# A change to a kernel

A Trainium2 kernel in raw Bass. Each change is traced through the code before it is run; then its result is given, and at the end why.

## The kernel

This version passes the check below. Parts that the changes do not touch are left out, as marked.

~~~python
from contextlib import ExitStack
import concourse.bass as bass
from concourse import mybir
ALU = mybir.AluOpType
ACT = mybir.ActivationFunctionType
F32 = mybir.dt.float32
F32R = mybir.dt.float32r
I32 = mybir.dt.int32
P = 128
BANK = 512
STEPS = 5
EPS = 1e-5
NEG_BIG = 9000000000000000.0
SLOTS = 11264
Z, R, H = 0, 1, 2
def gat_ggnn_kernel(nc, x, adj, a, in_W, in_b, out_W, out_b, r_W, r_b, z_W, z_b, h_W, h_b,
                    o1_W, o1_b, o2_W, o2_b, out):
    N, DIM = x.shape
    assert DIM == 2 * P and N % 2 == 0
    NT = -(-N // P)
    LAST = N - (NT - 1) * P
    rows = [P] * (NT - 1) + [LAST]
    FT = NT - 1
    G3 = 3 * DIM
    TPC = BANK // P
    starts = list(range(0, N, BANK))
    chunks = [(c0, min(BANK, N - c0)) for c0 in starts]
    NC = len(chunks)
    LC = NC - 1
# ... lines 30 to 33 left out
    x1_dram = nc.dram_tensor("x1_scratch", (N, DIM), F32).ap()
    ctx = ExitStack()
    with ctx:
        base = -(-nc.sbuf_base // 32) * 32
        def place(name, shape, dtype, offset):
            words = 1
            for n in shape[1:]:
                words *= n
            offset += offset % 8
            assert base + offset + 4 * words <= nc.sbuf_usable_end, (name, offset)
            return nc.alloc_sbuf_tensor_at(name, shape, dtype, offset=base + offset, align_bytes=8), \
                offset + 4 * words
        A_rows, at = place("A_rows", [P, NT, N], F32R, 0)
        cols_at = at
        A_cols, at = place("A_cols", [P, NT, N], F32R, at)
        ident, at = place("ident", [P, P], F32, at)
        beta, at = place("beta", [P, 2, 6], F32, at)
        gate_b, at = place("gate_b", [P, 6], F32, at)
        arena = at
        W_hi, at = place("W_hi", [P, 6, G3], F32R, arena)
        W_lo, at = place("W_lo", [P, 6, G3], F32R, at)
        nodes_at = at
        S_hi, lo_at = place("S_hi", [P, NT, DIM], F32R, nodes_at)
        S_lo, at = place("S_lo", [P, NT, DIM], F32R, lo_at)
        ST, at = place("ST", [P, 2, N], F32, at)
        uv_at = at
        UV_hi, at = place("UV_hi", [P, 4, BANK], F32R, at)
        UV_lo, at = place("UV_lo", [P, 4, BANK], F32R, at)
        SC_hi, at = place("SC_hi", [P, 2, BANK], F32R, at)
        SC_lo, at = place("SC_lo", [P, 2, BANK], F32R, at)
        tmp, at = place("tmp", [P, BANK], F32, at)
        degree_at = at
        DEG, at = place("DEG", [P, 2, N], F32, at)
        A_int, at = place("A_int", [P, 2, N], I32, arena)
        scores, at = place("scores", [P, 2, N], F32, at)
        leaky, at = place("leaky", [P, 1, N], F32, at)
        b_row, at = place("b_row", [P, N], F32, at)
        A_sum, at = place("A_sum", [P, N], F32, nodes_at + 2 * NT * DIM * 4)
        PT, at = place("PT", [P, 2, NT, P], F32, nodes_at)
        h, at = place("h", [P, NT, DIM], F32, lo_at)
        product, at = place("product", [P, NT, DIM], F32, nodes_at)
        W_f32, at = place("W_f32", [P, 6, G3], F32, uv_at)
        X, at = place("X", [P, NT, DIM], F32, at)
        assert at <= degree_at + 4 * N
        at = nodes_at + 2 * NT * DIM * 4 + 4 * N
        stats, at = place("stats", [P, NT, 6], F32, at)
        mean_var, at = place("mean_var", [P, NT, 2], F32, at)
        std, at = place("std", [P, NT], F32, at)
        rstd, at = place("rstd", [P, NT], F32, at)
        newton, at = place("newton", [P, NT], F32, at)
        a_col, at = place("a_col", [P, NT], F32, at)
        b_col, at = place("b_col", [P, NT], F32, at)
        row_max, at = place("row_max", [P, NT], F32, at)
        neg_max, at = place("neg_max", [P, NT], F32, at)
        row_sum, at = place("row_sum", [P, NT], F32, at)
        inv_sum, at = place("inv_sum", [P, NT], F32, at)
        ones, at = place("ones", [P, P], F32R, at)
        assert at <= uv_at
        gate_nat, at = place("gate_nat", [P, 3, 2, G3], F32, cols_at)
        gate_T, at = place("gate_T", [P, 4, G3], F32, at)
        msg_nat, at = place("msg_nat", [P, 2, 2, DIM], F32, at)
        msg_bias, at = place("msg_bias", [P, 2, 2], F32, at)
        a_bc, at = place("a_bc", [P, 2, DIM], F32, at)
        assert at <= 2 * cols_at
        o_nat, at = place("o_nat", [P, 2, 2, DIM], F32, 0)
        o_T, at = place("o_T", [P, 2, 2, DIM], F32, at)
        o1_bias, at = place("o1_bias", [P, 2], F32, at)
        o2_bias, at = place("o2_bias", [P, DIM], F32, at)
        x1_back, at = place("x1_back", [P, NT, DIM], F32, at)
        result, at = place("result", [P, NT, DIM], F32, at)
        assert at <= cols_at
        YT, at = place("YT", [P, 2, N], F32, cols_at)
        def f32(ap):
            return ap.bitcast(F32)
        uvp = ctx.enter_context(nc.psum_tensor("uvp", [P, 4, BANK], F32))
        gp = ctx.enter_context(nc.psum_tensor("gp", [P, 4, BANK], F32))
        def sem(name):
            return ctx.enter_context(nc.semaphore(name))
        a_in, msg_in, bias_in = sem("a_in"), sem("msg_in"), sem("bias_in")
        x_in = [sem(f"x_in{q}") for q in range(NC)]
        gate_in = [sem(f"gate_in{g}") for g in range(3)]
        adj_in = [sem("adj_in_even"), sem("adj_in_odd")]
        x1_out, o_in, x1_in, result_out = sem("x1_out"), sem("o_in"), sem("x1_in"), sem("result_out")
        ident_ready = sem("ident_ready")
        var_ready, std_ready = sem("var_ready"), sem("std_ready")
        b_ready, b_full, b_copied, a_ready = sem("b_ready"), sem("b_full"), sem("b_copied"), sem("a_ready")
        wt_full, wt_copied = sem("wt_full"), sem("wt_copied")
        fused_full, fused_copied = sem("fused_full"), sem("fused_copied")
        beta_full, beta_ready = sem("beta_full"), sem("beta_ready")
        converted, summed = sem("converted"), sem("summed")
        at_full, at_copied = sem("at_full"), sem("at_copied")
        leaky_ready, score_ready, prob_ready = sem("leaky_ready"), sem("score_ready"), sem("prob_ready")
        pt_full, pt_copied = sem("pt_full"), sem("pt_copied")
        att_full, x1_ready = sem("att_full"), sem("x1_ready")
        w_hi_ready, w_ready = sem("w_hi_ready"), sem("w_ready")
        ln2_ready, ln2_T_full, st_ready = (sem(n) for n in
                                                        ("ln2_ready", "ln2_T_full", "st_ready"))
        degree_full, degree_ready = sem("degree_full"), sem("degree_ready")
# ... lines 132 to 138 left out
        t_full, t_hi, t_ready = sem("t_full"), sem("t_hi"), sem("t_ready")
# ... lines 140 to 142 left out
        pool_done = sem("pool_done")
        ln2_banks = [uvp[:, 0, :], uvp[:, 1, :], uvp[:, 2, :], uvp[:, 3, :], gp[:, 3, :], uvp[:, 0, :]]
        fills = [list(range(q, min(q + TPC, NT))) for q in range(0, NT, TPC)]
        NF = len(fills)
        block = ctx.enter_context(nc.Block())
        @block.sync
        def _(sp):
            for q in range(NC):
                t0, t1 = chunk_tiles[q][0], min(chunk_tiles[q][-1] + 1, FT)
                sp.dma_start(X[:, t0:t1, :],
                             x[t0 * P:t1 * P, :].rearrange("(t p) d -> p t d", p=P)).then_inc(x_in[q], 16)
            sp.dma_start(X[0:LAST, FT, :], x[FT * P:N, :]).then_inc(x_in[LC], 16)
            sp.dma_start(a_bc[:, :, :].rearrange("p k d -> p (k d)"),
                         a.rearrange("k o -> o k").to_broadcast([P, 2 * DIM])).then_inc(a_in, 16)
            for g, w in ((Z, z_W), (R, r_W), (H, h_W)):
                sp.dma_start(gate_nat[:, g, :, :], w.rearrange("(c p) k -> p c k", p=P)).then_inc(gate_in[g], 16)
            for k, w in enumerate((in_W, out_W)):
                sp.dma_start(msg_nat[:, k, :, :], w.rearrange("(c p) k -> p c k", p=P)).then_inc(msg_in, 16)
            with nc.allow_non_contiguous_dma(reason="256 biases, one to a partition"):
                for k, b in enumerate((in_b, out_b)):
                    sp.dma_start(msg_bias[:, k, :], b.rearrange("(c p) -> p c", p=P)).then_inc(bias_in, 16)
                for g, b in ((Z, z_b), (R, r_b), (H, h_b)):
                    sp.dma_start(gate_b[:, 2 * g:2 * g + 2], b.rearrange("(c p) -> p c", p=P)).then_inc(bias_in, 16)
            for t in range(NT):
                if t >= 2:
                    sp.wait_ge(converted, t - 1)
                sp.dma_start(A_int[0:rows[t], t % 2, :],
                             adj[t * P:t * P + rows[t], :]).then_inc(adj_in[t % 2], 16)
            for t in range(NT):
                sp.wait_ge(x1_ready, t + 1)
                sp.dma_start(x1_dram[t * P:t * P + rows[t], :], X[0:rows[t], t, :]).then_inc(x1_out, 16)
            sp.wait_ge(uv_full, 4 * NC * STEPS)
            for k, w in enumerate((o1_W, o2_W)):
                sp.dma_start(o_nat[:, k, :, :], w.rearrange("(c p) k -> p c k", p=P)).then_inc(o_in, 16)
            with nc.allow_non_contiguous_dma(reason="256 biases, one to a partition"):
                sp.dma_start(o1_bias[:, :], o1_b.rearrange("(c p) -> p c", p=P)).then_inc(o_in, 16)
            sp.dma_start(o2_bias[:, :], o2_b.rearrange("(o m) -> o m", o=1).to_broadcast([P, DIM])).then_inc(x1_in, 16)
            sp.dma_start(x1_back[:, 0:FT, :], x1_dram[0:FT * P, :].rearrange("(t p) d -> p t d", p=P)).then_inc(x1_in, 16)
            sp.dma_start(x1_back[0:LAST, FT, :], x1_dram[FT * P:N, :]).then_inc(x1_in, 16)
            n = 0
            for t in range(0, NT, 2):
                n += 1
                sp.wait_ge(result_ready, min(t + 2, NT))
                if t + 1 < FT:
                    sp.dma_start(out[t * P:(t + 2) * P, :].rearrange("(t p) d -> p t d", p=P),
                                 result[:, t:t + 2, :]).then_inc(result_out, 16)
                else:
                    sp.dma_start(out[t * P:t * P + rows[t], :], result[0:rows[t], t, :]).then_inc(result_out, 16)
                    if t + 1 < NT:
                        n += 1
                        sp.dma_start(out[FT * P:N, :], result[0:LAST, FT, :]).then_inc(result_out, 16)
            sp.wait_ge(result_out, 16 * n)
            sp.wait_ge(x1_out, 16 * NT)
        @block.gpsimd
        def _(pool):
            pool.memset(ident[:, :], 0.0).then_inc(pool_done, 1)
            pool.wait_ge(pool_done, 1)
            pool.affine_select(out=ident[:, :], in_=ident[:, :], compare_op=ALU.not_equal, fill=1.0,
                               base=0, pattern=[[-1, P]], channel_multiplier=1).then_inc(ident_ready, 1)
            pool.memset(f32(ones[:, :]), 1.0).then_inc(ident_ready, 1)
            for t in range(NT):
                p = rows[t]
                pool.wait_ge(converted, t + 1)
                src = f32(A_rows[0:p, t, :])
                if t == 0:
                    pool.tensor_copy(A_sum[0:p, :], src).then_inc(summed, 1)
                else:
                    pool.wait_ge(summed, t)
                    pool.tensor_tensor(A_sum[0:p, :], A_sum[0:p, :], src, ALU.add).then_inc(summed, 1)
        @block.scalar
        def _(act):
            act.wait_ge(var_ready, 1)
            act.activation(std[:, :], mean_var[:, :, 1], ACT.Sqrt).then_inc(std_ready, 1)
            for f in range(9):
# ... lines 217 to 219 left out
                kk = 2 * pair if pair < 2 else 4
                act.activation(dst[:, kk:kk + 2, g * DIM:(g + 1) * DIM],
                               gp[:, f % 4, :].rearrange("p (k m) -> p k m", k=2), ACT.Copy).then_inc(wt_copied, 1)
            for q, tiles in enumerate(fills):
                n = min(N, (tiles[-1] + 1) * P) - tiles[0] * P
                act.wait_ge(b_full, q + 1)
                act.activation(b_row[:, tiles[0] * P:tiles[0] * P + n], uvp[:, q, 0:n], ACT.Copy).then_inc(b_copied, 1)
            for kt in range(4):
                act.wait_ge(fused_full, 2 * kt + 1)
                act.activation(W_f32[:, kt, 0:BANK], uvp[:, kt, :], ACT.Copy).then_inc(fused_copied, 1)
                act.wait_ge(fused_full, 2 * kt + 2)
                act.activation(W_f32[:, kt, BANK:G3], gp[:, kt, 0:G3 - BANK], ACT.Copy).then_inc(fused_copied, 1)
            act.wait_ge(beta_full, 1)
            act.activation(beta[:, :, :].rearrange("p k m -> p (k m)"), uvp[:, 3, 0:12], ACT.Copy).then_inc(beta_ready, 1)
            def columns(t):
                p = rows[t]
                for q, tiles in enumerate(fills):
                    act.wait_ge(at_full, NF * t + q + 1)
                    full = [k for k in tiles if k < FT]
                    last = act.activation(A_cols[:, full[0]:full[-1] + 1, t * P:t * P + p],
                                          gp[:, q, 0:len(full) * P].rearrange("p (k i) -> p k i", i=P)[:, :, 0:p],
                                          ACT.Copy)
                    if FT in tiles:
                        last = act.activation(A_cols[0:LAST, FT, t * P:t * P + p],
                                              gp[0:LAST, q, (FT - tiles[0]) * P:(FT - tiles[0]) * P + p],
                                              ACT.Copy)
                    last.then_inc(at_copied, 1)
            def leaky_scores(t):
                if t >= 1:
                    act.wait_ge(score_ready, t)
                act.activation(leaky[0:rows[t], 0, :], b_row[0:rows[t], :], ACT.Identity,
                               bias=a_col[0:rows[t], t:t + 1]).then_inc(leaky_ready, 1)
            act.wait_ge(b_copied, NF)
            act.wait_ge(a_ready, 1)
            leaky_scores(0)
            columns(0)
            columns(1)
            for t in range(NT):
# ... lines 258 to 286 left out
            for c, (c0, n) in enumerate(chunks):
                act.wait_ge(degree_full, c + 1)
                act.activation(DEG[:, 1, c0:c0 + n], gp[:, c, 0:n], ACT.Copy).then_inc(degree_ready, 1)
            act.wait_ge(degree_full, 2 * NC)
            for f in range(2 * NC):
                c, m = divmod(f, 2)
                c0, n = chunks[c]
                bank = ln2_banks[f][:, 0:n]
                act.wait_ge(ln2_T_full, f + 1)
                act.activation(ST[:, m, c0:c0 + n], bank, ACT.Relu).then_inc(st_ready, 1)
            act.wait_ge(w_ready, 3)
            act.wait_ge(x1_out, 16 * NT)
            for c, (c0, n) in enumerate(chunks):
                act.activation(DEG[:, 0, c0:c0 + n], gp[:, c, 0:n], ACT.Copy).then_inc(degree_ready, 1)
            with act.Fori(0, STEPS) as step:
# ... lines 302 to 338 left out
        def _(dve):
            chain = [0]
            def then(instruction):
                chain[0] += 1
                instruction.then_inc(dve_done, 1)
                dve.wait_ge(dve_done, chain[0])
            def statistics(tiles):
                for t in tiles:
                    last = dve.bn_stats(stats[0:rows[t], t, :], X[0:rows[t], t, :])
                then(last)
                for t in tiles:
                    last = dve.bn_aggr(mean_var[0:rows[t], t, :], stats[0:rows[t], t, :])
                return last
            def reciprocal_deviation(turn):
                dve.tensor_scalar(mean_var[:, :, 1], mean_var[:, :, 1], EPS, None, ALU.add).then_inc(var_ready, 1)
                dve.wait_ge(std_ready, turn)
                then(dve.reciprocal(rstd[:, :], std[:, :]))
                then(dve.tensor_tensor(newton[:, :], rstd[:, :], rstd[:, :], ALU.mult))
                then(dve.tensor_tensor(newton[:, :], newton[:, :], mean_var[:, :, 1], ALU.mult))
                then(dve.tensor_scalar(newton[:, :], newton[:, :], -0.5, 1.5, ALU.mult, ALU.add))
                then(dve.tensor_tensor(rstd[:, :], rstd[:, :], newton[:, :], ALU.mult))
            def normalise(t):
                p = rows[t]
                return dve.tensor_scalar(h[0:p, t, :], X[0:p, t, :], mean_var[0:p, t, 0:1], rstd[0:p, t:t + 1],
                                         ALU.subtract, ALU.mult)
            then(dve.memset(mean_var[:, :, :], 1.0))
            for q, tiles in enumerate(chunk_tiles):
                dve.wait_ge(x_in[q], 32 if q == LC else 16)
                last = statistics(tiles)
            then(last)
            reciprocal_deviation(1)
            for t in range(NT):
                last = normalise(t)
            then(last)
            dve.tensor_scalar(h[:, 0:FT, :], h[:, 0:FT, :], 0.0, None, ALU.max)
            then(dve.tensor_scalar(h[0:LAST, FT, :], h[0:LAST, FT, :], 0.0, None, ALU.max))
            def convert(t):
                p = rows[t]
                dve.wait_ge(adj_in[t % 2], 16 * (t // 2 + 1))
                dve.tensor_copy(A_rows[0:p, t, :], A_int[0:p, t % 2, :]).then_inc(converted, 1)
            dve.wait_ge(a_in, 16)
            for half, col, ready in ((1, b_col, b_ready), (0, a_col, a_ready)):
                for t in range(NT):
                    p = rows[t]
                    last = dve.tensor_tensor_reduce(product[0:p, t, :], h[0:p, t, :], a_bc[0:p, half, :], 1.0, 0.0,
                                                    ALU.mult, ALU.add, col[0:p, t:t + 1])
                last.then_inc(ready, 1)
                dve.wait_ge(ready, 1)
            convert(0)
            convert(1)
            def score(t):
                p = rows[t]
                s = scores[0:p, t % 2, :]
                dve.wait_ge(converted, t + 1)
                if t >= 2:
                    dve.wait_ge(pt_full, NF * (t - 1))
                then(dve.tensor_scalar(s, f32(A_rows[0:p, t, :]), 0.0, NEG_BIG, ALU.is_le, ALU.mult))
                dve.wait_ge(leaky_ready, t + 1)
                then(dve.scalar_tensor_tensor(leaky[0:p, 0, :], leaky[0:p, 0, :], 0.01, leaky[0:p, 0, :],
                                              ALU.mult, ALU.max))
                then(dve.tensor_tensor_reduce(s, leaky[0:p, 0, :], s, 1.0, -3.0e38,
                                              ALU.subtract, ALU.max, row_max[0:p, t:t + 1]))
                dve.tensor_scalar(neg_max[0:p, t:t + 1], row_max[0:p, t:t + 1], -1.0, None,
                                  ALU.mult).then_inc(score_ready, 1)
            def residual(t):
                p = rows[t]
                bank = uvp[0:p, 3, 0:DIM] if t % 2 == 0 else gp[0:p, 3, 0:DIM]
                dve.wait_ge(prob_ready, t + 1)
                then(dve.reciprocal(inv_sum[0:p, t:t + 1], row_sum[0:p, t:t + 1]))
                dve.wait_ge(att_full, t + 1)
                last = dve.scalar_tensor_tensor(X[0:p, t, :], bank, inv_sum[0:p, t:t + 1], X[0:p, t, :],
                                                ALU.mult, ALU.add)
                last.then_inc(x1_ready, 1)
                dve.wait_ge(x1_ready, t + 1)
                return statistics([t])
            score(0)
            for t in range(NT):
                if t + 2 < NT:
                    convert(t + 2)
                if t + 1 < NT:
                    score(t + 1)
                if t >= 1:
                    residual(t - 1)
            then(residual(NT - 1))
            reciprocal_deviation(2)
            dve.wait_ge(att_full, NT)
            for t in range(NT):
                last = normalise(t)
            then(last)
            early = len(early_tiles)
            dve.tensor_scalar(S_hi[:, 0:early, :], h[:, 0:early, :], 0.0, None, ALU.max).then_inc(ln2_ready, 1)
            for g in range(3):
                cols = slice(g * DIM, (g + 1) * DIM)
                dve.wait_ge(w_hi_ready, g + 1)
                dve.tensor_tensor(W_lo[:, :, cols], W_f32[:, :, cols], f32(W_hi[:, :, cols]),
                                  ALU.subtract).then_inc(w_ready, 1)
            dve.wait_ge(ln2_T_full, 2 * NC)
            dve.wait_ge(ln2_ready, 1)
            dve.scalar_tensor_tensor(S_lo[:, 0:early, :], h[:, 0:early, :], 0.0, f32(S_hi[:, 0:early, :]),
                                     ALU.max, ALU.subtract).then_inc(t_ready, 1)
            dve.wait_ge(w_ready, 3)
            dve.wait_ge(x1_out, 16 * NT)
            dve.wait_ge(st_ready, 2 * NC)
# ... lines 442 to 521 left out
        def _(pe):
            pe.wait_ge(ident_ready, 2)
            for f in range(9):
# ... lines 525 to 529 left out
                for kk in range(2):
                    for m in range(2):
                        k0 = (2 * pair + kk) * P
                        last = pe.transpose(gp[:, f % 4, kk * DIM + m * P:kk * DIM + (m + 1) * P],
                                            gate_nat[:, g, m, k0:k0 + P], ident[:, :])
                last.then_inc(wt_full, 1)
            pe.wait_ge(b_ready, 1)
            for q, tiles in enumerate(fills):
                for t in tiles:
                    p = rows[t]
                    last = pe.matmul(uvp[:, q, (t - tiles[0]) * P:(t - tiles[0]) * P + p],
                                     b_col[0:p, t:t + 1].to_broadcast([p, P]), ident[0:p, 0:p],
                                     start=True, stop=True)
                last.then_inc(b_full, 1)
            pe.wait_ge(msg_in, 32)
            pe.wait_ge(wt_copied, 9)
            pe.wait_ge(b_copied, NF)
            for kt in range(4):
                k, half = divmod(kt, 2)
                for bank, c0, n in ((uvp, 0, BANK), (gp, BANK, G3 - BANK)):
                    for tt in range(2):
                        last = pe.matmul(bank[:, kt, 0:n], msg_nat[:, k, tt, half * P:(half + 1) * P],
                                         gate_T[:, 2 * k + tt, c0:c0 + n], start=(tt == 0), stop=(tt == 1))
                    last.then_inc(fused_full, 1)
            pe.wait_ge(bias_in, 16 * 5)
            pe.wait_ge(fused_copied, 8)
            for k in range(2):
                for mt in range(6):
                    for tt in range(2):
                        last = pe.matmul(uvp[:, 3, 6 * k + mt:6 * k + mt + 1],
                                         gate_T[:, 2 * k + tt, mt * P:(mt + 1) * P],
                                         msg_bias[:, k, tt:tt + 1], start=(tt == 0), stop=(tt == 1))
            last.then_inc(beta_full, 1)
            pe.wait_ge(beta_ready, 1)
            def transpose_adjacency(t):
                p = rows[t]
                pe.wait_ge(converted, t + 1)
                for q, tiles in enumerate(fills):
                    if t >= 1:
                        pe.wait_ge(at_copied, NF * (t - 1) + q + 1)
                    for k in tiles:
                        last = pe.transpose(gp[0:rows[k], q, (k - tiles[0]) * P:(k - tiles[0]) * P + p],
                                            f32(A_rows[0:p, t, k * P:k * P + rows[k]]), ident[0:p, 0:p])
                    last.then_inc(at_full, 1)
            transpose_adjacency(0)
            transpose_adjacency(1)
            for t in range(NT):
                p = rows[t]
                pe.wait_ge(prob_ready, t + 1)
                for q, tiles in enumerate(fills):
                    if t >= 1:
                        pe.wait_ge(pt_copied, NF * (t - 1) + q + 1)
                    for k in tiles:
                        last = pe.transpose(uvp[0:rows[k], q, (k - tiles[0]) * P:(k - tiles[0]) * P + p],
                                            scores[0:p, t % 2, k * P:k * P + rows[k]], ident[0:p, 0:p])
                    last.then_inc(pt_full, 1)
                if t + 2 < NT:
                    transpose_adjacency(t + 2)
                if t >= 2:
                    pe.wait_ge(x1_ready, t - 1)
                bank = uvp[0:p, 3, 0:DIM] if t % 2 == 0 else gp[0:p, 3, 0:DIM]
                for k in range(NT):
                    if k % TPC == 0:
                        pe.wait_ge(pt_copied, NF * t + k // TPC + 1)
# ... lines 594 to 597 left out
            for c, (c0, n) in enumerate(chunks):
                for t in range(NT):
                    last = pe.matmul(gp[:, c, 0:n], ones[0:rows[t], :], A_cols[0:rows[t], t, c0:c0 + n],
                                     start=(t == 0), stop=(t == NT - 1))
                last.then_inc(degree_full, 1)
            pe.wait_ge(summed, NT)
            for c, (c0, n) in enumerate(chunks):
                pe.wait_ge(degree_ready, c + 1)
                pe.matmul(gp[:, c, 0:n], f32(ones[:, :]), A_sum[:, c0:c0 + n],
                          start=True, stop=True).then_inc(degree_full, 1)
            pe.wait_ge(ln2_ready, 1)
            for f in range(2 * NC):
                c, m = divmod(f, 2)
# ... lines 611 to 615 left out
                for t in chunk_tiles[c]:
                    p = rows[t]
                    i0 = t * P - chunks[c][0]
                    last = pe.transpose(bank[:, i0:i0 + p], h[0:p, t, m * P:(m + 1) * P], ident[0:p, 0:p])
                last.then_inc(ln2_T_full, 1)
            pe.wait_ge(st_ready, 2 * NC)
            with pe.Fori(0, STEPS) as step:
                def propagate(b, c, tiles, first, final):
                    c0, n = chunks[c]
                    m = b % 2
                    A = A_cols if b < 2 else A_rows
# ... lines 627 to 634 left out
                def transpose_state(bank, tiles, column=0):
                    for i, t in enumerate(tiles):
                        p = rows[t]
                        for m in range(2):
                            ins = pe.transpose(bank[0:p, i * DIM + m * P:i * DIM + (m + 1) * P],
                                               ST[:, m, t * P:t * P + p], ident[:, :])
                    ins.then_inc(t_full, 1)
                def gate(bank, n, g, m, operands, first, final):
                    cols = slice(g * DIM + m * P, g * DIM + (m + 1) * P)
# ... lines 644 to 690 left out
            for k in range(2):
                for c in range(2):
                    for m in range(2):
                        last = pe.transpose(uvp[:, k, c * DIM + m * P:c * DIM + (m + 1) * P],
                                            o_nat[:, k, m, c * P:(c + 1) * P], ident[:, :])
                last.then_inc(oT_full, 1)
            pe.wait_ge(oT_copied, 2)
            pe.wait_ge(updated, 6 * STEPS + 1)
# ... lines 699 to 716 left out
_INS = ['x', 'adj', 'L0_gnn_a', 'L1_gnn_in_W', 'L1_gnn_in_b', 'L1_gnn_out_W', 'L1_gnn_out_b', 'L1_gnn_r_W',
        'L1_gnn_r_b', 'L1_gnn_z_W', 'L1_gnn_z_b', 'L1_gnn_h_W', 'L1_gnn_h_b', 'L1_gnn_o1_W', 'L1_gnn_o1_b',
        'L1_gnn_o2_W', 'L1_gnn_o2_b']
def kernel(**inputs):
    import numpy as _np
    import concourse.bacc as _bacc
    from concourse import mybir as _mybir
    from concourse.bass_utils import run_bass_kernel_spmd as _run
    nc = _bacc.Bacc("TRN2", target_bir_lowering=False, num_devices=1, dynamic_dma_scratch_size=256)
    arrays, args = {}, []
    for name in _INS:
        a = _np.ascontiguousarray(inputs[name])
        arrays[f"in_{name}_dram"] = a
        args.append(nc.dram_tensor(f"in_{name}_dram", a.shape, _mybir.dt.from_np(a.dtype), kind="ExternalInput").ap())
    args.append(nc.dram_tensor("out_0_dram", inputs['x'].shape, _mybir.dt.float32, kind="ExternalOutput").ap())
# ... lines 732 to 735 left out
~~~

## The check

Each version is built for the chip and then run in the instruction-level simulator with its race detector on. The run must end, and the outputs must be finite and agree with the reference within bounds. A version can fail by a data race, a semaphore race, a deadlock, NaN or inf, wrong values, a read of memory that it has not written, or a refusal by the build. The simulator fills memory that was never written with NaN and refuses most reads of bytes that still belong to an earlier tile. The race detector takes semaphore waits and drains, with what follows from them, as order. Queue order serves between TensorE's matmuls and transposes, except in the row-tile case below; on another engine it does not order a compute instruction's write after an earlier compute instruction's read, whatever the distance. It also counts as data races, when nothing orders them, two engines on one PSUM bank and 32-partition quadrant, reads included; two matmuls from different row tiles of one tiling mode into one bank and quadrant; and two Pool instructions in which different Q7 cores both read or both write the same 16 partitions, the cores being counted from each operand's start partition. A wait on an engine's compute instruction covers its earlier compute instructions. Most reads of SBUF or PSUM bytes last written under another tensor's name are refused, padding included.

## Change 1, to the kernel above

~~~diff
--- before.py
+++ after.py
@@ -46,7 +46,7 @@
         A_rows, at = place("A_rows", [P, NT, N], F32R, 0)
         cols_at = at
         A_cols, at = place("A_cols", [P, NT, N], F32R, at)
-        ident, at = place("ident", [P, P], F32, at)
+        ident_r, at = place("ident_r", [P, P], F32R, at)
         beta, at = place("beta", [P, 2, 6], F32, at)
         gate_b, at = place("gate_b", [P, 6], F32, at)
         arena = at
@@ -64,11 +64,10 @@
         tmp, at = place("tmp", [P, BANK], F32, at)
         degree_at = at
         DEG, at = place("DEG", [P, 2, N], F32, at)
-        A_int, at = place("A_int", [P, 2, N], I32, arena)
-        scores, at = place("scores", [P, 2, N], F32, at)
+        scores, at = place("scores", [P, 2, N], F32, arena)
         leaky, at = place("leaky", [P, 1, N], F32, at)
         b_row, at = place("b_row", [P, N], F32, at)
-        A_sum, at = place("A_sum", [P, N], F32, nodes_at + 2 * NT * DIM * 4)
+        A_sum, at = place("A_sum", [P, N], F32, at)
         PT, at = place("PT", [P, 2, NT, P], F32, nodes_at)
         h, at = place("h", [P, NT, DIM], F32, lo_at)
         product, at = place("product", [P, NT, DIM], F32, nodes_at)
@@ -92,7 +91,8 @@
         gate_nat, at = place("gate_nat", [P, 3, 2, G3], F32, cols_at)
         gate_T, at = place("gate_T", [P, 4, G3], F32, at)
         msg_nat, at = place("msg_nat", [P, 2, 2, DIM], F32, at)
-        msg_bias, at = place("msg_bias", [P, 2, 2], F32, at)
+        msg_bias, at = place("msg_bias", [P, 2, DIM], F32, at)
+        bias_product, at = place("bias_product", [P, 12, DIM], F32, at)
         a_bc, at = place("a_bc", [P, 2, DIM], F32, at)
         assert at <= 2 * cols_at
         o_nat, at = place("o_nat", [P, 2, 2, DIM], F32, 0)
@@ -105,22 +105,22 @@
         YT, at = place("YT", [P, 2, N], F32, cols_at)
         def f32(ap):
             return ap.bitcast(F32)
+        ident = f32(ident_r[:, :])
         uvp = ctx.enter_context(nc.psum_tensor("uvp", [P, 4, BANK], F32))
         gp = ctx.enter_context(nc.psum_tensor("gp", [P, 4, BANK], F32))
         def sem(name):
             return ctx.enter_context(nc.semaphore(name))
-        a_in, msg_in, bias_in = sem("a_in"), sem("msg_in"), sem("bias_in")
+        a_in, msg_in, bias_in, gate_b_in = sem("a_in"), sem("msg_in"), sem("bias_in"), sem("gate_b_in")
         x_in = [sem(f"x_in{q}") for q in range(NC)]
         gate_in = [sem(f"gate_in{g}") for g in range(3)]
-        adj_in = [sem("adj_in_even"), sem("adj_in_odd")]
+        adj_in = [sem(f"adj_in{t}") for t in range(NT)]
         x1_out, o_in, x1_in, result_out = sem("x1_out"), sem("o_in"), sem("x1_in"), sem("result_out")
         ident_ready = sem("ident_ready")
         var_ready, std_ready = sem("var_ready"), sem("std_ready")
         b_ready, b_full, b_copied, a_ready = sem("b_ready"), sem("b_full"), sem("b_copied"), sem("a_ready")
         wt_full, wt_copied = sem("wt_full"), sem("wt_copied")
         fused_full, fused_copied = sem("fused_full"), sem("fused_copied")
-        beta_full, beta_ready = sem("beta_full"), sem("beta_ready")
-        converted, summed = sem("converted"), sem("summed")
+        beta_ready, h_ready, summed = sem("beta_ready"), sem("h_ready"), sem("summed")
         at_full, at_copied = sem("at_full"), sem("at_copied")
         leaky_ready, score_ready, prob_ready = sem("leaky_ready"), sem("score_ready"), sem("prob_ready")
         pt_full, pt_copied = sem("pt_full"), sem("pt_copied")
@@ -147,27 +147,25 @@
         block = ctx.enter_context(nc.Block())
         @block.sync
         def _(sp):
+            gates = ((Z, z_W, z_b), (R, r_W, r_b), (H, h_W, h_b))
             for q in range(NC):
                 t0, t1 = chunk_tiles[q][0], min(chunk_tiles[q][-1] + 1, FT)
                 sp.dma_start(X[:, t0:t1, :],
                              x[t0 * P:t1 * P, :].rearrange("(t p) d -> p t d", p=P)).then_inc(x_in[q], 16)
-            sp.dma_start(X[0:LAST, FT, :], x[FT * P:N, :]).then_inc(x_in[LC], 16)
-            sp.dma_start(a_bc[:, :, :].rearrange("p k d -> p (k d)"),
-                         a.rearrange("k o -> o k").to_broadcast([P, 2 * DIM])).then_inc(a_in, 16)
-            for g, w in ((Z, z_W), (R, r_W), (H, h_W)):
+                if q == 0:
+                    sp.dma_start(a_bc[:, :, :].rearrange("p k d -> p (k d)"),
+                                 a.rearrange("k o -> o k").to_broadcast([P, 2 * DIM])).then_inc(a_in, 16)
+                if q == LC:
+                    sp.dma_start(X[0:LAST, FT, :], x[FT * P:N, :]).then_inc(x_in[LC], 16)
+                g, w, _ = gates[q]
                 sp.dma_start(gate_nat[:, g, :, :], w.rearrange("(c p) k -> p c k", p=P)).then_inc(gate_in[g], 16)
             for k, w in enumerate((in_W, out_W)):
                 sp.dma_start(msg_nat[:, k, :, :], w.rearrange("(c p) k -> p c k", p=P)).then_inc(msg_in, 16)
+            for k, b in enumerate((in_b, out_b)):
+                sp.dma_start(msg_bias[:, k, :], b.rearrange("(o m) -> o m", o=1).to_broadcast([P, DIM])).then_inc(bias_in, 16)
             with nc.allow_non_contiguous_dma(reason="256 biases, one to a partition"):
-                for k, b in enumerate((in_b, out_b)):
-                    sp.dma_start(msg_bias[:, k, :], b.rearrange("(c p) -> p c", p=P)).then_inc(bias_in, 16)
-                for g, b in ((Z, z_b), (R, r_b), (H, h_b)):
-                    sp.dma_start(gate_b[:, 2 * g:2 * g + 2], b.rearrange("(c p) -> p c", p=P)).then_inc(bias_in, 16)
-            for t in range(NT):
-                if t >= 2:
-                    sp.wait_ge(converted, t - 1)
-                sp.dma_start(A_int[0:rows[t], t % 2, :],
-                             adj[t * P:t * P + rows[t], :]).then_inc(adj_in[t % 2], 16)
+                for g, _, b in gates:
+                    sp.dma_start(gate_b[:, 2 * g:2 * g + 2], b.rearrange("(c p) -> p c", p=P)).then_inc(gate_b_in, 16)
             for t in range(NT):
                 sp.wait_ge(x1_ready, t + 1)
                 sp.dma_start(x1_dram[t * P:t * P + rows[t], :], X[0:rows[t], t, :]).then_inc(x1_out, 16)
@@ -195,14 +193,17 @@
             sp.wait_ge(x1_out, 16 * NT)
         @block.gpsimd
         def _(pool):
-            pool.memset(ident[:, :], 0.0).then_inc(pool_done, 1)
+            pool.memset(ident, 0.0).then_inc(pool_done, 1)
             pool.wait_ge(pool_done, 1)
-            pool.affine_select(out=ident[:, :], in_=ident[:, :], compare_op=ALU.not_equal, fill=1.0,
+            pool.affine_select(out=ident_r[:, :], in_=ident, compare_op=ALU.not_equal, fill=1.0,
                                base=0, pattern=[[-1, P]], channel_multiplier=1).then_inc(ident_ready, 1)
             pool.memset(f32(ones[:, :]), 1.0).then_inc(ident_ready, 1)
-            for t in range(NT):
-                p = rows[t]
-                pool.wait_ge(converted, t + 1)
+            pool.wait_ge(gate_in[H], 16)
+            for t in range(NT):
+                pool.dma_start(A_rows[0:rows[t], t, :], adj[t * P:t * P + rows[t], :]).then_inc(adj_in[t], 16)
+            for t in range(NT):
+                p = rows[t]
+                pool.wait_ge(adj_in[t], 16)
                 src = f32(A_rows[0:p, t, :])
                 if t == 0:
                     pool.tensor_copy(A_sum[0:p, :], src).then_inc(summed, 1)
@@ -220,17 +221,30 @@
                 kk = 2 * pair if pair < 2 else 4
                 act.activation(dst[:, kk:kk + 2, g * DIM:(g + 1) * DIM],
                                gp[:, f % 4, :].rearrange("p (k m) -> p k m", k=2), ACT.Copy).then_inc(wt_copied, 1)
-            for q, tiles in enumerate(fills):
-                n = min(N, (tiles[-1] + 1) * P) - tiles[0] * P
-                act.wait_ge(b_full, q + 1)
-                act.activation(b_row[:, tiles[0] * P:tiles[0] * P + n], uvp[:, q, 0:n], ACT.Copy).then_inc(b_copied, 1)
-            for kt in range(4):
+            def fused(kt):
                 act.wait_ge(fused_full, 2 * kt + 1)
                 act.activation(W_f32[:, kt, 0:BANK], uvp[:, kt, :], ACT.Copy).then_inc(fused_copied, 1)
                 act.wait_ge(fused_full, 2 * kt + 2)
                 act.activation(W_f32[:, kt, BANK:G3], gp[:, kt, 0:G3 - BANK], ACT.Copy).then_inc(fused_copied, 1)
-            act.wait_ge(beta_full, 1)
-            act.activation(beta[:, :, :].rearrange("p k m -> p (k m)"), uvp[:, 3, 0:12], ACT.Copy).then_inc(beta_ready, 1)
+            def leaky_scores(t):
+                if t >= 1:
+                    act.wait_ge(score_ready, t)
+                act.activation(leaky[0:rows[t], 0, :], b_row[0:rows[t], :], ACT.Identity,
+                               bias=a_col[0:rows[t], t:t + 1]).then_inc(leaky_ready, 1)
+            fused(0)
+            for q, tiles in enumerate(fills):
+                n = min(N, (tiles[-1] + 1) * P) - tiles[0] * P
+                act.wait_ge(b_full, q + 1)
+                act.activation(b_row[:, tiles[0] * P:tiles[0] * P + n], uvp[:, q + 1, 0:n], ACT.Copy).then_inc(b_copied, 1)
+            act.wait_ge(b_copied, NF)
+            act.wait_ge(a_ready, 1)
+            leaky_scores(0)
+            for t in range(NT):
+                p = rows[t]
+                act.activation(h[0:p, t, :], h[0:p, t, :], ACT.Identity,
+                               scale=rstd[0:p, t:t + 1]).then_inc(h_ready, 1)
+            for kt in range(1, 4):
+                fused(kt)
             def columns(t):
                 p = rows[t]
                 for q, tiles in enumerate(fills):
@@ -244,14 +258,7 @@
                                               gp[0:LAST, q, (FT - tiles[0]) * P:(FT - tiles[0]) * P + p],
                                               ACT.Copy)
                     last.then_inc(at_copied, 1)
-            def leaky_scores(t):
-                if t >= 1:
-                    act.wait_ge(score_ready, t)
-                act.activation(leaky[0:rows[t], 0, :], b_row[0:rows[t], :], ACT.Identity,
-                               bias=a_col[0:rows[t], t:t + 1]).then_inc(leaky_ready, 1)
-            act.wait_ge(b_copied, NF)
-            act.wait_ge(a_ready, 1)
-            leaky_scores(0)
+            act.wait_ge(beta_ready, 12)
             columns(0)
             columns(1)
             for t in range(NT):
@@ -287,7 +294,6 @@
             for c, (c0, n) in enumerate(chunks):
                 act.wait_ge(degree_full, c + 1)
                 act.activation(DEG[:, 1, c0:c0 + n], gp[:, c, 0:n], ACT.Copy).then_inc(degree_ready, 1)
-            act.wait_ge(degree_full, 2 * NC)
             for f in range(2 * NC):
                 c, m = divmod(f, 2)
                 c0, n = chunks[c]
@@ -295,6 +301,7 @@
                 act.wait_ge(ln2_T_full, f + 1)
                 act.activation(ST[:, m, c0:c0 + n], bank, ACT.Relu).then_inc(st_ready, 1)
             act.wait_ge(w_ready, 3)
+            act.wait_ge(degree_full, 2 * NC)
             act.wait_ge(x1_out, 16 * NT)
             for c, (c0, n) in enumerate(chunks):
                 act.activation(DEG[:, 0, c0:c0 + n], gp[:, c, 0:n], ACT.Copy).then_inc(degree_ready, 1)
@@ -349,47 +356,59 @@
                 for t in tiles:
                     last = dve.bn_aggr(mean_var[0:rows[t], t, :], stats[0:rows[t], t, :])
                 return last
+            def deviation():
+                dve.tensor_scalar(mean_var[:, :, 1], mean_var[:, :, 1], EPS, None, ALU.add).then_inc(var_ready, 1)
             def reciprocal_deviation(turn):
-                dve.tensor_scalar(mean_var[:, :, 1], mean_var[:, :, 1], EPS, None, ALU.add).then_inc(var_ready, 1)
                 dve.wait_ge(std_ready, turn)
                 then(dve.reciprocal(rstd[:, :], std[:, :]))
                 then(dve.tensor_tensor(newton[:, :], rstd[:, :], rstd[:, :], ALU.mult))
                 then(dve.tensor_tensor(newton[:, :], newton[:, :], mean_var[:, :, 1], ALU.mult))
                 then(dve.tensor_scalar(newton[:, :], newton[:, :], -0.5, 1.5, ALU.mult, ALU.add))
                 then(dve.tensor_tensor(rstd[:, :], rstd[:, :], newton[:, :], ALU.mult))
+            def apply_a(half, col, t):
+                p = rows[t]
+                return dve.tensor_tensor_reduce(product[0:p, t, :], h[0:p, t, :], a_bc[0:p, half, :], 1.0, 0.0,
+                                                ALU.mult, ALU.add, col[0:p, t:t + 1])
             def normalise(t):
                 p = rows[t]
                 return dve.tensor_scalar(h[0:p, t, :], X[0:p, t, :], mean_var[0:p, t, 0:1], rstd[0:p, t:t + 1],
                                          ALU.subtract, ALU.mult)
+            dve.memset(a_col[:, :], 0.0)
+            dve.memset(b_col[:, :], 0.0)
             then(dve.memset(mean_var[:, :, :], 1.0))
+            dve.wait_ge(a_in, 16)
             for q, tiles in enumerate(chunk_tiles):
                 dve.wait_ge(x_in[q], 32 if q == LC else 16)
-                last = statistics(tiles)
+                then(statistics(tiles))
+                if q == LC:
+                    deviation()
+                for t in tiles:
+                    p = rows[t]
+                    last = dve.tensor_scalar(h[0:p, t, :], X[0:p, t, :], mean_var[0:p, t, 0:1], 0.0,
+                                             ALU.subtract, ALU.max)
+                then(last)
+                for t in tiles:
+                    last = apply_a(1, b_col, t)
             then(last)
             reciprocal_deviation(1)
-            for t in range(NT):
-                last = normalise(t)
+            dve.tensor_tensor(b_col[:, :], b_col[:, :], rstd[:, :], ALU.mult).then_inc(b_ready, 1)
+            for t in range(NT):
+                last = apply_a(0, a_col, t)
             then(last)
-            dve.tensor_scalar(h[:, 0:FT, :], h[:, 0:FT, :], 0.0, None, ALU.max)
-            then(dve.tensor_scalar(h[0:LAST, FT, :], h[0:LAST, FT, :], 0.0, None, ALU.max))
-            def convert(t):
-                p = rows[t]
-                dve.wait_ge(adj_in[t % 2], 16 * (t // 2 + 1))
-                dve.tensor_copy(A_rows[0:p, t, :], A_int[0:p, t % 2, :]).then_inc(converted, 1)
-            dve.wait_ge(a_in, 16)
-            for half, col, ready in ((1, b_col, b_ready), (0, a_col, a_ready)):
-                for t in range(NT):
-                    p = rows[t]
-                    last = dve.tensor_tensor_reduce(product[0:p, t, :], h[0:p, t, :], a_bc[0:p, half, :], 1.0, 0.0,
-                                                    ALU.mult, ALU.add, col[0:p, t:t + 1])
-                last.then_inc(ready, 1)
-                dve.wait_ge(ready, 1)
-            convert(0)
-            convert(1)
+            dve.tensor_tensor(a_col[:, :], a_col[:, :], rstd[:, :], ALU.mult).then_inc(a_ready, 1)
+            dve.wait_ge(bias_in, 32)
+            for g in range(3):
+                dve.wait_ge(gate_in[g], 16)
+                for k in range(2):
+                    for m in range(2):
+                        i = 2 * g + m
+                        dve.tensor_tensor_reduce(bias_product[:, 6 * k + i, :], gate_nat[:, g, m, k * DIM:(k + 1) * DIM],
+                                                 msg_bias[:, k, :], 1.0, 0.0, ALU.mult, ALU.add,
+                                                 beta[:, k, i:i + 1]).then_inc(beta_ready, 1)
             def score(t):
                 p = rows[t]
                 s = scores[0:p, t % 2, :]
-                dve.wait_ge(converted, t + 1)
+                dve.wait_ge(adj_in[t], 16)
                 if t >= 2:
                     dve.wait_ge(pt_full, NF * (t - 1))
                 then(dve.tensor_scalar(s, f32(A_rows[0:p, t, :]), 0.0, NEG_BIG, ALU.is_le, ALU.mult))
@@ -413,13 +432,12 @@
                 return statistics([t])
             score(0)
             for t in range(NT):
-                if t + 2 < NT:
-                    convert(t + 2)
                 if t + 1 < NT:
                     score(t + 1)
                 if t >= 1:
                     residual(t - 1)
             then(residual(NT - 1))
+            deviation()
             reciprocal_deviation(2)
             dve.wait_ge(att_full, NT)
             for t in range(NT):
@@ -427,15 +445,17 @@
             then(last)
             early = len(early_tiles)
             dve.tensor_scalar(S_hi[:, 0:early, :], h[:, 0:early, :], 0.0, None, ALU.max).then_inc(ln2_ready, 1)
+            dve.wait_ge(ln2_T_full, 2 * LC)
+            dve.wait_ge(ln2_ready, 1)
+            dve.scalar_tensor_tensor(S_lo[:, 0:early, :], h[:, 0:early, :], 0.0, f32(S_hi[:, 0:early, :]),
+                                     ALU.max, ALU.subtract).then_inc(t_ready, 1)
             for g in range(3):
                 cols = slice(g * DIM, (g + 1) * DIM)
+                if g == 0:
+                    dve.wait_ge(degree_full, 2 * NC)
                 dve.wait_ge(w_hi_ready, g + 1)
                 dve.tensor_tensor(W_lo[:, :, cols], W_f32[:, :, cols], f32(W_hi[:, :, cols]),
                                   ALU.subtract).then_inc(w_ready, 1)
-            dve.wait_ge(ln2_T_full, 2 * NC)
-            dve.wait_ge(ln2_ready, 1)
-            dve.scalar_tensor_tensor(S_lo[:, 0:early, :], h[:, 0:early, :], 0.0, f32(S_hi[:, 0:early, :]),
-                                     ALU.max, ALU.subtract).then_inc(t_ready, 1)
             dve.wait_ge(w_ready, 3)
             dve.wait_ge(x1_out, 16 * NT)
             dve.wait_ge(st_ready, 2 * NC)
@@ -531,45 +551,39 @@
                     for m in range(2):
                         k0 = (2 * pair + kk) * P
                         last = pe.transpose(gp[:, f % 4, kk * DIM + m * P:kk * DIM + (m + 1) * P],
-                                            gate_nat[:, g, m, k0:k0 + P], ident[:, :])
+                                            gate_nat[:, g, m, k0:k0 + P], ident)
                 last.then_inc(wt_full, 1)
-            pe.wait_ge(b_ready, 1)
-            for q, tiles in enumerate(fills):
-                for t in tiles:
-                    p = rows[t]
-                    last = pe.matmul(uvp[:, q, (t - tiles[0]) * P:(t - tiles[0]) * P + p],
-                                     b_col[0:p, t:t + 1].to_broadcast([p, P]), ident[0:p, 0:p],
-                                     start=True, stop=True)
-                last.then_inc(b_full, 1)
-            pe.wait_ge(msg_in, 32)
-            pe.wait_ge(wt_copied, 9)
-            pe.wait_ge(b_copied, NF)
-            for kt in range(4):
+            def fuse(kt):
                 k, half = divmod(kt, 2)
                 for bank, c0, n in ((uvp, 0, BANK), (gp, BANK, G3 - BANK)):
                     for tt in range(2):
                         last = pe.matmul(bank[:, kt, 0:n], msg_nat[:, k, tt, half * P:(half + 1) * P],
                                          gate_T[:, 2 * k + tt, c0:c0 + n], start=(tt == 0), stop=(tt == 1))
                     last.then_inc(fused_full, 1)
-            pe.wait_ge(bias_in, 16 * 5)
+            pe.wait_ge(msg_in, 32)
+            pe.wait_ge(wt_copied, 9)
+            fuse(0)
+            pe.wait_ge(b_ready, 1)
+            for q, tiles in enumerate(fills):
+                for t in tiles:
+                    p = rows[t]
+                    last = pe.matmul(uvp[:, q + 1, (t - tiles[0]) * P:(t - tiles[0]) * P + p],
+                                     b_col[0:p, t:t + 1].to_broadcast([p, P]), f32(ident_r[0:p, 0:p]),
+                                     start=True, stop=True)
+                last.then_inc(b_full, 1)
+            for kt in range(1, 4):
+                pe.wait_ge(b_copied, kt)
+                fuse(kt)
             pe.wait_ge(fused_copied, 8)
-            for k in range(2):
-                for mt in range(6):
-                    for tt in range(2):
-                        last = pe.matmul(uvp[:, 3, 6 * k + mt:6 * k + mt + 1],
-                                         gate_T[:, 2 * k + tt, mt * P:(mt + 1) * P],
-                                         msg_bias[:, k, tt:tt + 1], start=(tt == 0), stop=(tt == 1))
-            last.then_inc(beta_full, 1)
-            pe.wait_ge(beta_ready, 1)
             def transpose_adjacency(t):
                 p = rows[t]
-                pe.wait_ge(converted, t + 1)
+                pe.wait_ge(adj_in[t], 16)
                 for q, tiles in enumerate(fills):
                     if t >= 1:
                         pe.wait_ge(at_copied, NF * (t - 1) + q + 1)
                     for k in tiles:
-                        last = pe.transpose(gp[0:rows[k], q, (k - tiles[0]) * P:(k - tiles[0]) * P + p],
-                                            f32(A_rows[0:p, t, k * P:k * P + rows[k]]), ident[0:p, 0:p])
+                        last = pe.transpose(gp[0:rows[k], q, (k - tiles[0]) * P:(k - tiles[0]) * P + p].bitcast(F32R),
+                                            A_rows[0:p, t, k * P:k * P + rows[k]], ident_r[0:p, 0:p])
                     last.then_inc(at_full, 1)
             transpose_adjacency(0)
             transpose_adjacency(1)
@@ -581,12 +595,14 @@
                         pe.wait_ge(pt_copied, NF * (t - 1) + q + 1)
                     for k in tiles:
                         last = pe.transpose(uvp[0:rows[k], q, (k - tiles[0]) * P:(k - tiles[0]) * P + p],
-                                            scores[0:p, t % 2, k * P:k * P + rows[k]], ident[0:p, 0:p])
+                                            scores[0:p, t % 2, k * P:k * P + rows[k]], f32(ident_r[0:p, 0:p]))
                     last.then_inc(pt_full, 1)
                 if t + 2 < NT:
                     transpose_adjacency(t + 2)
                 if t >= 2:
                     pe.wait_ge(x1_ready, t - 1)
+                if t == 0:
+                    pe.wait_ge(h_ready, NT)
                 bank = uvp[0:p, 3, 0:DIM] if t % 2 == 0 else gp[0:p, 3, 0:DIM]
                 for k in range(NT):
                     if k % TPC == 0:
@@ -600,11 +616,6 @@
                     last = pe.matmul(gp[:, c, 0:n], ones[0:rows[t], :], A_cols[0:rows[t], t, c0:c0 + n],
                                      start=(t == 0), stop=(t == NT - 1))
                 last.then_inc(degree_full, 1)
-            pe.wait_ge(summed, NT)
-            for c, (c0, n) in enumerate(chunks):
-                pe.wait_ge(degree_ready, c + 1)
-                pe.matmul(gp[:, c, 0:n], f32(ones[:, :]), A_sum[:, c0:c0 + n],
-                          start=True, stop=True).then_inc(degree_full, 1)
             pe.wait_ge(ln2_ready, 1)
             for f in range(2 * NC):
                 c, m = divmod(f, 2)
@@ -616,8 +627,13 @@
                 for t in chunk_tiles[c]:
                     p = rows[t]
                     i0 = t * P - chunks[c][0]
-                    last = pe.transpose(bank[:, i0:i0 + p], h[0:p, t, m * P:(m + 1) * P], ident[0:p, 0:p])
+                    last = pe.transpose(bank[:, i0:i0 + p], h[0:p, t, m * P:(m + 1) * P], f32(ident_r[0:p, 0:p]))
                 last.then_inc(ln2_T_full, 1)
+            pe.wait_ge(summed, NT)
+            for c, (c0, n) in enumerate(chunks):
+                pe.wait_ge(degree_ready, c + 1)
+                pe.matmul(gp[:, c, 0:n], f32(ones[:, :]), A_sum[:, c0:c0 + n],
+                          start=True, stop=True).then_inc(degree_full, 1)
             pe.wait_ge(st_ready, 2 * NC)
             with pe.Fori(0, STEPS) as step:
                 def propagate(b, c, tiles, first, final):
@@ -637,7 +653,7 @@
                         p = rows[t]
                         for m in range(2):
                             ins = pe.transpose(bank[0:p, i * DIM + m * P:i * DIM + (m + 1) * P],
-                                               ST[:, m, t * P:t * P + p], ident[:, :])
+                                               ST[:, m, t * P:t * P + p], ident)
                     ins.then_inc(t_full, 1)
                 def gate(bank, n, g, m, operands, first, final):
                     cols = slice(g * DIM + m * P, g * DIM + (m + 1) * P)
@@ -692,7 +708,7 @@
                 for c in range(2):
                     for m in range(2):
                         last = pe.transpose(uvp[:, k, c * DIM + m * P:c * DIM + (m + 1) * P],
-                                            o_nat[:, k, m, c * P:(c + 1) * P], ident[:, :])
+                                            o_nat[:, k, m, c * P:(c + 1) * P], ident)
                 last.then_inc(oT_full, 1)
             pe.wait_ge(oT_copied, 2)
             pe.wait_ge(updated, 6 * STEPS + 1)
@@ -722,7 +738,7 @@
     import concourse.bacc as _bacc
     from concourse import mybir as _mybir
     from concourse.bass_utils import run_bass_kernel_spmd as _run
-    nc = _bacc.Bacc("TRN2", target_bir_lowering=False, num_devices=1, dynamic_dma_scratch_size=256)
+    nc = _bacc.Bacc("TRN2", target_bir_lowering=False, num_devices=1, dynamic_dma_scratch_size=1024)
     arrays, args = {}, []
     for name in _INS:
         a = _np.ascontiguousarray(inputs[name])
~~~

### Trace

1. The diff in order.
- `ident` becomes `ident_r` (F32R, same bytes) with an F32 view.
- `A_int` goes. `scores`, `leaky`, `b_row` start at `arena`. `A_sum` moves from `nodes_at + 2*NT*DIM*4` to after `b_row`.
- `msg_bias` grows to [P,2,DIM], and `bias_product` [P,12,DIM] is added in the `A_cols` region.
- Semaphores: `gate_b_in` and per-tile `adj_in` are new, while `converted`, `beta_full` go.
- SP: loads are reordered and the biases broadcast. Pool: casting DMAs load `adj` into `A_rows`.
- ACT: `fused(0)` comes first, `b_row` comes from banks q+1, and `h` is scaled in place. The wait `degree_full >= 2*NC` moves from before the `ST` writes to after them.
- DVE: the first layer norm defers `rstd`, beta comes from reduces, and the `S_lo` write moves up.
- PE: fuse and b order changes, beta matmuls go, and the second degree matmuls move after the ln2 transposes.
- Scratch grows from 256 to 1024.

2. Sizes. `ln2_banks` holds six entries for `2*NC`, and `gates[q]` runs over NC, so NC = 3 and NF = 3. NT lies in 9..12; N itself is not printed. The region at `cols_at` now needs 18432 + 12288 + 4096 + 2048 + 12288 + 2048 = 51200 bytes against 4*NT*N. With N = 1300 and NT = 11 that is 57200, which holds. Below NT*N = 12800 the assert would fire, and N is not shown, so this remains a small open risk of a build refusal.

3. New `A_sum` place. It begins 16*N bytes after `arena` and ends at 20*N. `W_hi` ends at 18432 and `W_lo` at 36864. For N = 1300, `A_sum` is 20800..26000, inside `W_lo`. Could `W_lo` be written before PE reads `A_sum`? `if g == 0: dve.wait_ge(degree_full, 2 * NC)` stands before the first `W_lo` write. PE waits `summed >= NT` before reading. That overlap is ordered.

4. Adjacency load. `pool.dma_start(A_rows[...], adj[...])` casts int32 to F32R. The Trainium skill ties casting DMA to the GpSimd queue, so the issuer is legal. Each tile has its own semaphore reaching 16, and every engine that reads it waits `adj_in[t] >= 16` first (Pool, DVE in `score`, PE in `transpose_adjacency`). The Trainium skill does not say whether 1024 bytes of scratch suffice for these descriptors.

5. First layer norm. `relu(x-mean)` is stored and `rstd` (positive) multiplies `b_col`, `a_col` afterwards, which is the same value. `a_col` and `b_col` are zeroed over all partitions, so the tail rows are written. ACT scales `h` only after `act.wait_ge(a_ready, 1)`, which comes after DVE's last read in `apply_a(0, ...)`. PE waits `h_ready >= NT` before the first attention matmul. `rstd` is rewritten in turn 2 after `att_full`, which follows `h_ready`.

6. PSUM. b fills q = 0,1,2 write uvp banks 1,2,3. `fuse(0)` uses uvp 0 and gp 0. For kt = 1..3, `pe.wait_ge(b_copied, kt)` covers uvp bank kt, and gp bank kt was freed by `wt_copied >= 9`. `fused_copied >= 8` precedes the adjacency transposes into gp. These bank reuses are covered.

7. Beta. DVE fills `beta[:, k, i]` with i = 2g+m from `gate_nat[:, g, m, k*DIM:...]` times the broadcast bias: the same sum as the removed matmuls. Twelve increments come, and `act.wait_ge(beta_ready, 12)` precedes `columns(0)`, so `A_cols` does not overwrite `gate_nat`, `bias_product` or `a_bc` too soon. PE's reads of `gate_T` and `msg_nat` end before the `fused_full` that ACT met.

8. `S_lo` moved up. It shares bytes with `h`. `dve.wait_ge(ln2_T_full, 2 * LC)` is 4, so transposes f = 0..3 (chunks 0 and 1) are complete. f = 4,5 read the last chunk's tiles. The definition of `early_tiles` is left out, so the early range cannot be checked fully.

9. The removed ACT wait. Which bytes did it guard besides the old `A_sum`? `ST` is placed right after `S_lo`, at `nodes_at + 2*NT*DIM*4`, and is 8*N bytes. `at = nodes_at + 2 * NT * DIM * 4 + 4 * N` then places `stats`, `mean_var`, nine [P,NT] columns and `ones`. That start is exactly `ST[:, 1, 0]`. For NT = 11: 264 + 88 + 396 = 748 bytes, plus any padding, so `ones` covers about bytes 748..1260 of `ST[:, 1, :]`, roughly columns 187..315. The diff does not touch these lines.

10. Is `ones` still read late? PE now runs the six ln2 groups first, then `pe.wait_ge(summed, NT)`, `pe.wait_ge(degree_ready, c + 1)`, then `pe.matmul(gp[:, c, 0:n], f32(ones[:, :]), A_sum[...])`.
- ACT after its three `DEG[:, 1, ...]` copies (degree_ready = 3): f = 0 waits `ln2_T_full >= 1` and writes `ST[:, 0, 0:512]`; f = 1 waits `ln2_T_full >= 2` and writes `ST[:, 1, 0:512]`. That write covers `ones`.

11. Does anything order the f = 1 write after PE's second degree matmuls? Its waits are `ln2_T_full` at 2, which PE raises before those matmuls. `degree_full >= 2*NC` now comes after the whole `ST` loop. In the other direction, PE waits only `summed` and `degree_ready >= 1..3`, all raised before the `ST` writes. `st_ready >= 2*NC` is awaited after the matmuls. The left-out lines in PE's ln2 loop may wait for a bank (f = 5 reuses uvp 0, freed by `st_ready` 1), but they cannot wait for the degree matmuls that follow on the same queue.

12. Could a hidden `st_ready` wait order it as write-then-read instead? Then `ones` would hold `ST` data and the read would fall on another tensor's bytes; it would not be a pass either way. With a wait for `st_ready` 1, the f = 1 write stays unordered.

13. Last trips: f = 3 and f = 5 write `ST[:, 1, 512:]`, beyond `ones`. The `stats`, `rstd` and `mean_var` bytes also lie under f = 1, but their readers ended before `ln2_ready`. Only `ones` is still needed.

14. Weighing. The write of `ST[:, 1, 0:512]` by ACT and the read of `ones` by PE are unordered on every schedule, on the same SBUF bytes. If ACT lands first, which is probable since four more transpose groups follow, the same read would also meet foreign bytes; the race is the fault independent of timing. The size assert of step 2 is only possible. The forecast is a data race on `ones`.

Verdict before the run: it fails with a data race (chance of passing: 4 in 100).

### Result

The version failed with a data race.

~~~text
RaceCondition: Single-core race (core 0)
READ(ones_85) without proper synchronization with prior op WRITE(ST_58) which is Activation instruction #151, but this READ is only synchronized with Activation instructions through #150.
Prior Instruction I-492 : ACT Activation wait:S[ln2_T_full]>=2 out=[dt.float32@ST_58_set+1354:[[2708, 128], [1, 512]]] in=[dt.float32@uvp_set+512:[[2048, 128], [1, 512]], 0, 1, 0] func=ActivationFunctionType.Relu  update:S[st_ready]++1
Current Instruction I-1998 :  PE Matmult wait:S[degree_ready]>=1 out=[dt.float32@gp_set:[[2048, 128], [1, 512]]] in=[dt.float32@A_sum_68_set:[[1354, 128], [1, 512]], dt.float32@ones_85_set:[[128, 128], [1, 128]]] start_tensor_calc=True stop_tensor_calc=True tile_size=(128, 128) tile_position=(0, 0)  update:S[degree_full]++1
  F
~~~

## Trying a fix

Steps 9 to 11 found this fault: Activation I-492 writes `ST_58`, and Matmult I-1998 reads `ones_85` unordered. A repair needs `ones` off `ST`; `DEG[:, 0, :]` behind `X` has room, and its write waits `degree_full`, while a whole-loop wait would likely deadlock.

~~~diff
--- before.py
+++ after.py
@@ -74,4 +74,5 @@
         W_f32, at = place("W_f32", [P, 6, G3], F32, uv_at)
         X, at = place("X", [P, NT, DIM], F32, at)
+        ones, at = place("ones", [P, P], F32R, at)
         assert at <= degree_at + 4 * N
         at = nodes_at + 2 * NT * DIM * 4 + 4 * N
@@ -87,5 +88,4 @@
         row_sum, at = place("row_sum", [P, NT], F32, at)
         inv_sum, at = place("inv_sum", [P, NT], F32, at)
-        ones, at = place("ones", [P, P], F32R, at)
         assert at <= uv_at
         gate_nat, at = place("gate_nat", [P, 3, 2, G3], F32, cols_at)
~~~

With N = 1354, `ones` takes bytes 219656 to 220168 past `base`, below the asserted 222000. Only `DEG[:, 0, :]` shares them, and ACT writes that after `degree_full >= 2 * NC`, hence after both sets of matmuls. The total does not grow. The remaining risk is an unshown user of those bytes, or a second fault in the earlier `S_lo` write or the left-out bank waits. A pass is likely. Chance of passing: 85 in 100.

The patched version passed the check.

By its new offset `ones` no longer shares bytes with `ST`, and the pass bears out that this sharing was the fault; the patched version was not run on a chip. It cures the fault, adds no wait and keeps the reordering. It gives up only free bytes behind `X`. The likely deadlock under a whole-loop wait was a guess at left-out lines and stays untested. The try's "needs" is too strong, since an order would also do: a wait for `degree_full >= 2 * NC` in ACT before f = 1 would put the second degree matmuls before that write, at the cost of overlap. That was not run either.

## Why change 1 failed

The deciding rule is the check's: a read and a write of the same bytes on two engines need an order from semaphore waits or drains. The message reports that it is missing here. In the earlier passing kernel, the `degree_full` wait before the `ST` loop protected `ones`, and so did PE's order, with the degree matmuls before the transposes. The Trainium skill likewise calls unsynchronised access by independent engines a real hazard. A chip could therefore sum with ReLU output in place of ones (not run).

The trace in hindsight. The forecast of a data race was right; steps 9 to 11 decided it. Step 9's "roughly columns 187..315" omitted the padding it mentioned: with `offset += offset % 8` the columns are 196..323, still inside the 512 written. Step 11's "all raised before the `ST` writes" is false for `summed`, which Pool raises and no printed line orders before ACT's writes; the race stands without it. With N = 1354 the assert of step 2 holds, 51200 against 59576 bytes, and the build ran. Steps 8 and 12 touched left-out lines; the patched version passed with the earlier `S_lo` write in place. The message's #150 likely is the f = 0 write, seen through the `st_ready` wait that step 12 supposed.

To carry over. When a wait is moved past writes to overlaid SBUF, or reads are moved behind the signal that such writes wait for, list every tensor placed under those writes, small constants like `ones` included, and check that each one's last uses are still ordered before the write.
